# A change to a kernel

A Trainium2 kernel in raw Bass. Each change is traced through the code before it is run; then its result is given, and at the end why.

## The inputs

From the reference program:

~~~python
kernel_name = 'mk_xattn_ffn_d2_seqx_r8_8dd846'
~~~

The reference program's inputs, by name, type and shape:

~~~text
x: float32 [8, 128, 128]
ctx_1024: float32 [8, 77, 128]
L0_ffn_q_w: float32 [128, 128]
L0_ffn_q_b: float32 [128]
L0_ffn_k_w: float32 [128, 64]
L0_ffn_k_b: float32 [64]
L0_ffn_v_w: float32 [128, 64]
L0_ffn_v_b: float32 [64]
L0_ffn_o_w: float32 [128, 128]
L0_ffn_o_b: float32 [128]
L0_ffn_router_w: float32 [128, 8]
L0_ffn_router_b: float32 [8]
L0_ffn_w1: float32 [8, 128, 256]
L0_ffn_b1: float32 [8, 256]
L0_ffn_w2: float32 [8, 256, 128]
L0_ffn_b2: float32 [8, 128]
L1_xattn_w_sim: float32 [384]
L1_xattn_b_sim: float32 [1]
L1_xattn_W_qv: float32 [512, 128]
L1_xattn_b_qv: float32 [128]
L1_ffn_Wr: float32 [8, 128]
L1_ffn_W1: float32 [8, 128, 512]
L1_ffn_b1: float32 [8, 512]
L1_ffn_W2: float32 [8, 512, 128]
L1_ffn_b2: float32 [8, 128]
~~~

## The kernel

This version passes the check below. Parts that the changes do not touch are left out, as marked.

~~~python
import concourse.bass as bass
from concourse import mybir
from contextlib import ExitStack
FP32 = mybir.dt.float32
FP32R = mybir.dt.float32r
BF16 = mybir.dt.bfloat16
U32 = mybir.dt.uint32
ALU = mybir.AluOpType
ACT = mybir.ActivationFunctionType
AX = mybir.AxisListType
P = 128
D = 128
S = 128
# ... lines 14 to 32 left out
GROUPS = 4
# ... lines 34 to 36 left out
FRONT = ((0, 2), (2, 2), (4, 4))
BANK_A, BANK_B = (5, 2, 6), (7, 3, 4)
NFRONT = len(FRONT)
# ... lines 40 to 42 left out
MROWS = P
STACKED = 2
PAIR_OF_ONES = 1.0 + 0x3F80 / 2 ** 23
def build(nc, x, ctx_in, q_w, q_b, k_w, k_b, v_w, v_b, o_w, o_b, router_w, router_b, w1, b1, w2, b2,
          w_sim, b_sim, w_qv, b_qv, wr, fw1, fb1, fw2, fb2, out):
    stack = ExitStack()
    with stack:
# ... lines 50 to 102 left out
        DIAG = MROWS + MUSED
        spare = xn[2][:, :, :].rearrange("p b d -> p (b d)")
        msp = spare.bitcast(BF16)[:, 0:2 * LANES * DIAG].rearrange("p (a c) -> p a c", a=2)
        mT = sb("mT", [MROWS, 2, LANES, S], BF16)
        pair1 = sb("pair1", [P, 1])
        selg = sb("selg", [MROWS, GROUPS, S], BF16)
        selg_m = spare[:, LANES * DIAG:LANES * DIAG + MROWS].rearrange("p (g c) -> p g c", g=GROUPS)
        selg_c = sb("selg_c", [MROWS, GROUPS])
# ... lines 111 to 119 left out
        rbo = sb("rbo", [P, E0])
        b1o = sb("b1o", [P, E0, F0])
        iota = sb("iota", [P, E0])
        lg = sb("lg", [P, BATCH, E0])
        ex = sb("ex", [P, BATCH, E0])
        pb = sb("pb", [P, BATCH, E0])
        lg7 = sb("lg7", [P, BATCH, E1])
        power = sb("power", [P, BATCH])
        eps = sb("eps", [P, 1])
        nil = sb("nil", [P, 1])
        t1 = sb("t1", [P, BATCH])
        t2 = sb("t2", [P, BATCH])
        t3 = sb("t3", [P, BATCH])
        top = sb("top", [P, BATCH, 8])
        topi = sb("topi", [P, BATCH, 8], U32)
        topf = sb("topf", [P, BATCH, 2])
        eq = sb("eq", [P, 2, BATCH, E0])
        comb = sb("comb", [P, BATCH, E0])
        combT = sb("combT", [E0, NHALF, T])
        w1s = sb("w1s", [P, E0, F0 * P + F0])
        w1_hi = sb("w1_hi", [D, E0, F0 * P], FP32R)
        w1_lo = sb("w1_lo", [D, E0, F0 * P], FP32R)
        w2s = sb("w2s", [P, E0 * F0, D])
        b2s = sb("b2s", [E0, D])
        wqv = sb("wqv", [D, 4, D])
        bqv = sb("bqv", [P, D])
        bsim = sb("bsim", [P, 1])
        flat = lambda v: v[:, :, :].rearrange("p h t -> p (h t)")
        x3T, x4T, x4_hi, x4_lo, prT = (flat(v) for v in (xT[2], xT[3], ao_hi, ao2, pT[1]))
        hqT, hhT = flat(qk), flat(res1)
        nbm = sb("nbm", [HALF, len(UNITS)])
        bex = sb("bex", [HALF, len(UNITS), S])
        bsum = sb("bsum", [HALF, len(UNITS)])
        brec = sb("brec", [HALF, len(UNITS)])
        batt = sb("batt", [HALF, len(UNITS), S])
        battc = sb("battc", [P, BATCH])
        hcbar = sb("hcbar", [D, BATCH])
        w14 = xn[1]
        x2b = xn[0]
        wrn = sb("wrn", [E1, D])
        wrT = sb("wrT", [D, E1])
        f1s = sb("f1s", [D, F1 * P])
        f1_hi = sb("f1_hi", [D, F1 * P], FP32R)
        f1_lo = sb("f1_lo", [D, F1 * P], FP32R)
        f2s = sb("f2s", [P, F1, D])
        fb2s = sb("fb2s", [P, D])
        ex7 = sb("ex7", [P, BATCH, E1])
        s7 = sb("s7", [P, BATCH])
        n7 = sb("n7", [P, BATCH])
        p7 = sb("p7", [P, BATCH])
        x3b = xn[2]
        ident = sb("ident", [P, P])
        identb = sb("identb", [P, P], BF16)
        selden = sb("selden", [P, P])
        ones = sb("ones", [P, P])
        NROW = E0 * F0 + F1 + 3 + 1 + 1
        R_FB1, R_SIM, R_OB, R_QK = E0 * F0, E0 * F0 + F1, E0 * F0 + F1 + 3, E0 * F0 + F1 + 4
        rows = sb("rows", [NROW, P])
        cols = sb("cols", [P, NROW])
        ps = stack.enter_context(nc.psum_tensor("ps", [P, 8, 512], FP32))
        scratch_q = nc.dram_tensor("scratch_q", (LAT, TERMS, BATCH * S), BF16, kind="Internal").ap()
        scratch_k = nc.dram_tensor("scratch_k", (LAT, TERMS, BATCH * S), BF16, kind="Internal").ap()
        names = """x_in0 x_in1 x_in2 ctx_in0 ctx_in1 ctx_in2 small_in wr_in qkw_in vw_in w1_in w2_in qv_in f_in
            ident_ok identb_ok selden_ok zero_q zero_q1 zero_k zero_v1 ones_v ones_ok wqk_ok
            cols_ps cols_ok wr_ps wr_ok ctxw_ok w2sq_ok w1_split f1_split woT_ps woT_ok obs_ok rwo_ps rwo_ok w1o_ps w1o_ok b1o_ok
            ln0_var ln1_var ln2_var ln3_var ln0_rstd ln1_rstd ln2_rstd ln3_rstd
            ln0_norm ln1_norm ln2_norm ln3_norm xT0_ps xT1_ps xT2_ps xT3_ps xT0_ok xT1_ok xT2_ok xT3_ok
            ctxT_ps ctxT_ok sc0_ps sc0_max pr0_ok rr0_ok pT0_ps pT0_ok av0_ps x1_ok
            qk_ps part0_ok v_ps v_ok part_ok parts_out1 parts_out2 stack_in1 stack_in2 selqk_ok rows_ps kq_ok qbd_ok
            s1_ps s1_max mrow_in msp_zero msp_ok selm_ok selc_ok selg_ok mT_ps mT_ok s2_ps p_ok av_ps un_ok den_ps ln_ok rden_ok ao_ok
            aohi_ok ao2_ok lg_ps lg_sub ex_ok comb_ok cT_ps cT_ok b2_ps x2_init
            h1_ps gelu_ok h2_ps moe_acc
            sr_ps sr_ok sim_ps sc1_ok sim_sub pr1_ok pn1_ok pT1_ps pT1_ok hq_ps hq_ok hh_ok
            mxT_ps nbm_ok eps_ok power_ok bex_ok batt_ok bT_ps bT_ok hb_ps hb_ok w14_ok x2b_ok qv_ps x3_ok
            x4hi_ok x4lo_ok l7_ps l7_sub ex7_ok p7_ok x3b_ok f1_ps g_ok f2_ps y_ok stored
            dve_step act_step pool_step""".split()
        s = {n: sem(n) for n in names}
        def counter(eng, steps):
            done = [0]
            def did(ins):
                ins.then_inc(steps, 1)
                done[0] += 1
                return done[0]
            def after(n):
                eng.wait_ge(steps, n)
            return did, after
        def halves(h):
            return slice(h * HALF, (h + 1) * HALF)
        def fseqs(u):
            return slice(FRONT[u][0], sum(FRONT[u]))
        def ftoks(u, i=None):
            a, n = FRONT[u]
            return slice(a * S, (a + n) * S) if i is None else slice((a + i) * S, (a + i + 1) * S)
        def front_of(b):
            return next(u for u in range(NFRONT) if b < sum(FRONT[u]))
        def seqs(u):
            return slice(UNITS[u][0], sum(UNITS[u]))
        def toks(u, i=None):
            a, n = UNITS[u]
            return slice(a * S, (a + n) * S) if i is None else slice((a + i) * S, (a + i + 1) * S)
        def through(u, each=1):
            return sum(UNITS[u]) * each
        bank_a, bank_b = (6, 4, 0), (7, 5, 1)
        def sums(k):
            return sum(UNITS[j // E0][1] for j in range(k))
        def wide(t):
            return lambda n: t.unsqueeze(2).to_broadcast([t.shape[0], t.shape[1], n])
        def h1_bank(k, c):
            if k % 2 == 0 or k >= 2 * E0:
                return c
            return (6 if k < E0 else 4) + c
        block = stack.enter_context(nc.Block())
        def stages_of(text):
            found = [w.partition(":") for w in text.split()]
            return [(name, tuple(int(a) for a in args.split(",")) if args else ()) for name, _, args in found]
        plan = stages_of("""
            z_sel:0 z_sel:1 z_wqk z_q:0 z_identb z_mask z_msp z_v:0 z_selg z_den z_q:1 z_v:1 z_v:2 a_q:0 a_q:1 a_q:2 a_q:3 a_v:0 a_v:1 a_k z_const
            warm:20 p1_stats:0 p1_ctx:0 p1_stats:1 p1_norm:0 p1_T:0 warm:4 p1_ctx:1 p1_norm:1 p1_scores:0 p1_T:1 warm:2
            p1_soft:0 p1_pT:0 p1_scores:1 p1_stats:2 p1_av:0 p1_soft:1 p1_ln:0 p1_pT:1 p1_norm:2 p1_norm1:0 setup
            p1_av:1 p1_T2:0 p1_ctx:2 p1_ln:1 p1_qk:0 p1_split:0 p1_T:2 p1_norm1:1 p1_T2:1 p1_v:0
            rows:0 rows:1 p1_qk:1 selg rows:2 rows:3 z_spare
        """)
        LEAD = 6
# ... lines 243 to 254 stand in the diff
            ('den', (2,)): "fold:4 fold:5 w1:3 w1:4",
            ('den', (3,)): "fold:6 fold:7 w1:5",
            ('av', (5, 1)): "w1:6 w1:7 fw1 fb",
            ('s2', (4, 2)): "ctxw:0",
            ('av', (4, 1)): "ctxw:1",
            ('s2', (5, 1)): "ao2:0",
            ('av', (5, 2)): "router:0",
            ('av', (6, 1)): "combine:0",
            ('s2', (7, 0)): "p4_ctx:0",
            ('s2', (7, 2)): "p4_ctx:1",
            ('s2', (7, 3)): "cT:0",
            ('un', (7,)): "m1:0,0,0",
            ('den', (7,)): "m1:0,0,1 b2:0",
        }
        attention = []
        for n in range(-LEAD, steps + 3):
            b, g = n // GROUPS, n % GROUPS
            ahead_b, ahead_g = (n + LEAD) // GROUPS, (n + LEAD) % GROUPS
            if n + LEAD < steps:
                attention.append(("s1", (ahead_b, ahead_g)))
                if ahead_g == GROUPS - 1:
                    attention.append(("msp", (ahead_b,)))
                if ahead_b == 0 and ahead_g == GROUPS - 1:
                    attention.append(("mT", (0,)))
            if 0 <= n < steps:
                attention.append(("s2", (b, g)))
            if n % 2 == 0 and 2 <= n <= steps:
                attention += [("av", (m // GROUPS, m % GROUPS)) for m in (n - 2, n - 1)]
            if g == 0 and b > 0:
                attention.append(("un", (b - 1,)))
            if g == 2 and 0 <= b < BATCH - 1:
                attention += [("mT", (b + 1,)), ("mrow", (b + 1,))]
            if g == 2 and b > 0:
                attention += [("den", (b - 1,)), ("norm", (b - 1,))]
        for stage in attention:
            plan += [stage] + stages_of(meanwhile.get(stage, ""))
        plan += stages_of("""
            m1:0,1,0 gelu:0,0 x2_init:0 acc:0,0 ao2:1 m1:0,1,1 gelu:0,1 m2:0,0 router:1 m1:0,2,0 gelu:0,2
            m1:0,2,1 gelu:0,3 m1:0,3,0 acc:0,1 acc:0,2 m1:0,3,1 m2:0,1 m1:0,4,0 m2:0,2 m1:0,4,1 m2:0,3 gelu:0,4
            combine:1 acc:0,3 m1:0,5,0 m2:0,4 acc:0,4 acc:0,5 m1:0,5,1 m1:0,6,0 x2_init:1 m1:0,6,1 gelu:0,5 cT:1
            m1:0,7,0 m2:0,5 b2:1 m2:0,6 x2b:0 gelu:0,6 m1:0,7,1 acc:0,6 m1:1,0,0 acc:0,7 m1:1,0,1 acc:1,0 gelu:0,7
            gelu:1,0 m1:1,1,0 gelu:1,1 m1:1,1,1 m2:0,7 m2:1,0 gelu:1,2 gelu:1,3 p4_ln:0 acc:1,1 m1:1,2,0 m1:1,2,1
            m1:1,3,0 gelu:1,4 gelu:1,5 m2:1,1 p4_norm:0 m1:1,3,1 m1:1,4,0 m1:1,4,1 m2:1,2 acc:1,2 m1:1,5,0 m2:1,3
            m1:1,5,1 acc:1,3 gelu:1,6 p4_T:0 m2:1,4 acc:1,4 m1:1,6,0 m1:1,6,1 acc:1,5 m1:1,7,0 m2:1,5 m1:1,7,1
            p4_simd:0 m1:2,0,0 m2:1,6 gelu:1,7 p4_sim:0 m1:2,0,1 acc:1,6 m2:1,7 p4_nbm:0 m1:2,1,0 p4_mx:0
            p4_probs:0 gelu:2,0 acc:1,7 m2:2,0 p4_ln:1 p4_exp:0 gelu:2,1 m1:2,1,1 p4_pT:0 m1:2,2,0 m2:2,1 gelu:2,2
            acc:2,0 p4_norm:1 m1:2,2,1 p4_hq:0 gelu:2,3 acc:2,1 p4_hh:0 m1:2,3,0 p4_T:1 gelu:2,4 x2b:1 m1:2,3,1
            m2:2,2 acc:2,2 m1:2,4,0 m1:2,4,1 p4_outd:0 p4_out:0 m1:2,5,0 m2:2,3 m1:2,5,1 acc:2,3 m2:2,4 m1:2,6,0
            gelu:2,5 p5_ln:0 m1:2,6,1 p4_simd:1 gelu:2,6 p4_sim:1 m2:2,5 p4_exp:1 gelu:2,7 m1:2,7,0 p4_mx:1 acc:2,4
            p4_nbm:1 p5_norm:0 p4_probs:1 acc:2,5 acc:2,6 m2:2,6 m1:2,7,1 p5_T:0 p4_pT:1 m2:2,7 acc:2,7 p5_router:0
            p4_ln:2 x2b:2 p4_hh:1 p4_norm:2 p4_hq:1 p5_f1:0,0 p5_f1:0,1 p5_f1:0,2 p4_T:2 p5_exp:0 p4_outd:1
            p4_out:1 p4_sim:2 p4_simd:2 p5_f1:0,3 p5_f2:0,0 p4_exp:2 p5_ln:1 p4_mx:2 p5_f2:0,1 p5_prob:0 p5_T:1
            p5_f2:0,2 p4_pT:2 p5_norm:1 p4_nbm:2 p4_probs:2 p5_router:1 p4_hh:2 p4_hq:2 p5_end:0 p5_exp:1 p5_f2:0,3
            p5_f1:1,0 p4_out:2 p5_f1:1,1 p5_f1:1,2 p5_f1:1,3 p5_T:2 p4_outd:2 p5_ln:2 p5_norm:2 p5_f2:1,0
            p5_router:2 p5_prob:1 p5_f2:1,1 p5_prob:2 p5_exp:2 p5_f1:2,0 p5_end:1 p5_end:2 p5_f1:2,1 p5_f1:2,2
            p5_f1:2,3 p5_f2:2,0 p5_f2:2,1
        """)
        def run(stages):
            for name, args in plan:
                if name in stages:
                    stages[name](*args)
        @block.sync
        def _(sp):
            xv = x.rearrange("b t d -> t b d")
            cv = ctx_in.rearrange("b t d -> t b d")
            for u in range(NFRONT):
                sp.dma_start(x0[:, fseqs(u), :], xv[:, fseqs(u), :]).then_inc(s[f"x_in{u}"], 16)
                sp.dma_start(ctxn[:, fseqs(u), :], cv[:, fseqs(u), :]).then_inc(s[f"ctx_in{u}"], 16)
            sp.dma_start(qw_full[:, :], q_w).then_inc(s["qkw_in"], 16)
            sp.dma_start(wqk[:, LAT:2 * LAT], k_w).then_inc(s["qkw_in"], 16)
            sp.dma_start(wv[:, :], v_w).then_inc(s["vw_in"], 16)
            sp.dma_start(vb[:, :], v_b.partition_broadcast(P)).then_inc(s["vw_in"], 16)
            small = [
                (rows[0:E0 * F0, :], b1.rearrange("e (c p) -> (e c) p", c=F0)),
                (rows[R_FB1:R_FB1 + F1, :], fb1[EID, :].rearrange("(c p) -> c p", c=F1)),
                (rows[R_SIM:R_SIM + 3, :], w_sim.rearrange("(c p) -> c p", c=3)),
                (rows[R_OB:R_OB + 1, :], o_b.rearrange("(a p) -> a p", a=1)),
                (rows[R_QK:R_QK + 1, 0:LAT].rearrange("a (h k) -> a h k", k=KPH),
                 q_b.rearrange("(a h d) -> a h d", a=1, d=HD)[:, :, 0:KPH]),
                (rows[R_QK:R_QK + 1, LAT:2 * LAT], k_b.rearrange("(a p) -> a p", a=1)),
            ]
            for dst, src in small:
                sp.dma_start(dst, src).then_inc(s["small_in"], 16)
            sp.dma_start(bsim[:, :], b_sim.partition_broadcast(P)).then_inc(s["wr_in"], 16)
            sp.dma_start(wrn[:, :], wr).then_inc(s["wr_in"], 16)
            sp.dma_start(wo[:, :], o_w[0:LAT, :]).then_inc(s["w1_in"], 16)
            sp.dma_start(w1s[:, :, 0:F0 * P], w1.rearrange("e p f -> p e f")).then_inc(s["w1_in"], 16)
            sp.dma_start(rw[:, :], router_w).then_inc(s["w1_in"], 16)
            sp.dma_start(rb[:, :], router_b.partition_broadcast(P)).then_inc(s["w1_in"], 16)
# ... lines 344 to 350 stand in the diff
                                 part[0:LAT, q:q + 1, c].to_broadcast([LAT, m, n])).then_inc(s[f"parts_out{u}"], 16)
# ... lines 352 to 357 stand in the diff
                    sp.wait_ge(s["zero_k"], 1)
                else:
                    sp.wait_ge(s["zero_q"], 3)
                    sp.wait_ge(s["qbd_ok"], GROUPS)
                d = slice(c.start - h * T, c.stop - h * T)
                for j in range(LANES):
                    rows_ = slice(ROWS * j, ROWS * j + USED)
                    sq = scratch_q[:, :, c].rearrange("(g j k) r n -> j (k r) g n", g=GROUPS, j=LANES)[j]
# ... lines 366 to 373 stand in the diff
                sp.dma_start(f2s[:, :, :], fw2[EID].rearrange("(c p) d -> p c d", c=F1)).then_inc(s["f_in"], 16)
                sp.dma_start(fb2s[:, :], fb2[EID].partition_broadcast(P)).then_inc(s["f_in"], 16)
            def max_rows(b):
                if b < STACKED:
                    return
                h, i = b // HALF, b % HALF
                sp.wait_ge(s["mT_ok"], b + 1)
                for q in range(PARTS):
                    sp.dma_start(qbd[h][USED + q:USED + q + 1, :, :, i * S:(i + 1) * S],
                                 mT[GROUPS * q:GROUPS * (q + 1), b % 2, :, :]).then_inc(s["mrow_in"], 16)
# ... lines 384 to 390 stand in the diff
            did, after = counter(pool, s["pool_step"])
            a = did(pool.memset(ident[:, :], 0.0))
            after(a)
            pool.affine_select(out=ident[:, :], in_=ident[:, :], compare_op=ALU.not_equal, fill=1.0, base=0,
                               pattern=[[-1, P]], channel_multiplier=1).then_inc(s["ident_ok"], 1)
            pool.memset(eps[:, :], LN_EPS).then_inc(s["eps_ok"], 1)
            def clear(flat):
                n, step = flat.shape[1], 1024
                for i in range(0, n, step):
                    last = pool.memset(flat[:, i:min(n, i + step)], 0)
                return last
            def sel_rows(tile, parts_terms, first):
                a = did(pool.memset(tile.rearrange("p q g c -> p (q g c)").bitcast(U32), 0))
                after(a)
                for q, terms in enumerate(parts_terms):
                    heads = tile[:, q, :, :].rearrange("p g (j c) -> p (g j) c", j=LANES)
                    for r in terms:
                        v = heads[:, :, r:USED:TERMS]
                        last = pool.affine_select(out=v, in_=v, compare_op=ALU.not_equal, fill=1.0, base=-first,
                                                  pattern=[[-KPH, HEADS], [-1, KPH]], channel_multiplier=1)
                last.then_inc(s["selqk_ok"], 1)
            def values(u):
                i, n = FRONT[u][0] % HALF, FRONT[u][1]
                v = vpad[u // 2][:, i:i + n]
                if u < NFRONT - 1:
                    a = did(clear(v.rearrange("p b g j c -> p (b g j c)").bitcast(U32)))
                    after(a)
                else:
                    pool.wait_ge(s["zero_v1"], 2)
                for g in range(GROUPS):
                    last = pool.memset(v[:, :, g, :, 16 + KPH * g:16 + KPH * (g + 1)], 1.0)
                last.then_inc(s["ones_v"], 1)
            def queries(h, a, n):
                for g in range(GROUPS):
                    last = pool.memset(qbd[h][:, g, :, a * S:(a + n) * S].bitcast(U32), 0)
                last.then_inc(s["zero_q"], 1)
            def spare_rows():
                pool.wait_ge(s["qbd_ok"], GROUPS)
                pool.memset(kst[0][0:ROWS, :, T // 2:T].bitcast(FP32), PAIR_OF_ONES).then_inc(s["zero_q"], 1)
            def select(i):
                if i == 0:
                    sel_rows(selk, [(0, 3, 5), (1, 4), (2,)], LAT)
                else:
                    sel_rows(selq, [(0, 1, 2), (3, 4), (5,)], 0)
            def pick_q():
                pool.wait_ge(s["qkw_in"], 32)
                pool.tensor_copy(wqk[:, 0:LAT].rearrange("p (h k) -> p h k", k=KPH),
                                 qw_full[:, :].rearrange("p (h d) -> p h d", d=HD)[:, :, 0:KPH]).then_inc(s["wqk_ok"], 1)
            def ident_b():
                a = did(pool.memset(identb[:, :], 0.0))
                after(a)
                pool.affine_select(out=identb[:, :], in_=identb[:, :], compare_op=ALU.not_equal, fill=1.0, base=0,
                                   pattern=[[-1, P]], channel_multiplier=1).then_inc(s["identb_ok"], 1)
            def group_mask():
                a = did(pool.memset(selg_m[:, :, :], 0.0))
                after(a)
                pool.affine_select(out=selg_m[:, :, :], in_=selg_m[:, :, :], compare_op=ALU.not_equal, fill=1.0, base=0,
                                   pattern=[[-1, GROUPS], [-GROUPS, MROWS // GROUPS]], channel_multiplier=1).then_inc(s["selm_ok"], 1)
            def maxima():
                pool.memset(msp[:, :, :], 0.0).then_inc(s["msp_zero"], 1)
            def group_rows():
                pool.wait_ge(s["selc_ok"], 1)
                pool.tensor_copy(selg[:, :, :], selg_c[:, :].unsqueeze(2).to_broadcast([MROWS, GROUPS, S])).then_inc(s["selg_ok"], 1)
            def denominators():
                for tile, base in ((selden, -16), (selnum, 0)):
                    a = did(pool.memset(tile[:, :], 0.0))
                    after(a)
                    v = tile[:, :].rearrange("p (j x) -> p j x", j=LANES)
                    for lo in (0, 16):
                        last = pool.affine_select(out=v[:, :, lo:lo + 16], in_=v[:, :, lo:lo + 16], compare_op=ALU.not_equal,
                                                  fill=1.0, base=base, pattern=[[-ROWS, LANES], [-1, 16]], channel_multiplier=1)
                last.then_inc(s["selden_ok"], 1)
            def constants():
                pool.memset(power[:, :], -0.5).then_inc(s["power_ok"], 1)
                for e in range(E0):
                    last = pool.memset(iota[:, e:e + 1], float(e))
                last.then_inc(s["power_ok"], 1)
            def split_w1(e):
                w = w1s[:, e, 0:F0 * P]
                pool.wait_ge(s["w1o_ok"], e + 1)
                a = did(pool.tensor_copy(w1_hi[:, e, :], w))
                after(a)
                pool.tensor_tensor(out=w1_lo[:, e, :], in0=w, in1=w1_hi[:, e, :].bitcast(FP32),
                                   op=ALU.subtract).then_inc(s["w1_split"], 1)
            def split_f1():
                pool.wait_ge(s["f_in"], 48)
                a = did(pool.tensor_copy(f1_hi[:, :], f1s[:, :]))
                after(a)
                pool.tensor_tensor(out=f1_lo[:, :], in0=f1s[:, :], in1=f1_hi[:, :].bitcast(FP32),
                                   op=ALU.subtract).then_inc(s["f1_split"], 1)
            def split_max(b):
                pool.wait_ge(s["s1_max"], GROUPS * (b + 1))
                pool.wait_ge(s["msp_zero"], 1)
                if b >= 2:
                    pool.wait_ge(s["mT_ps"], b - 1)
                v = nmax[:, b].rearrange("p g j -> p j g")
                r1 = nres1[:, b].rearrange("p g j -> p j g")
                m = msp[:, b % 2, :].rearrange("p (j c) -> p j c", j=LANES)[:, :, 0:MUSED].rearrange("p j (q g) -> p j q g", g=GROUPS)
                a = did(pool.tensor_copy(m[:, :, 0, :], v))
                after(a)
                a = did(pool.tensor_tensor(out=r1, in0=v, in1=m[:, :, 0, :], op=ALU.subtract))
                after(a)
                a = did(pool.tensor_copy(m[:, :, 1, :], r1))
                after(a)
                pool.tensor_tensor(out=m[:, :, 2, :], in0=r1, in1=m[:, :, 1, :], op=ALU.subtract).then_inc(s["msp_ok"], 1)
            def x2_bias(u):
                pool.wait_ge(s["moe_acc"], sums(E0 * (u + 1)))
                pool.wait_ge(s["qv_in"], 32)
                pool.tensor_tensor(out=x2b[:, seqs(u), :], in0=x2[:, seqs(u), :],
                                   in1=bqv[:, :].unsqueeze(1).to_broadcast([P, UNITS[u][1], D]), op=ALU.add).then_inc(s["x2b_ok"], 1)
            def rstd_of(i, u):
                pool.wait_ge(s[f"ln{i}_var"], u + 1)
                pool.wait_ge(s["power_ok"], 1)
                pool.tensor_tensor(out=rstd[:, i, seqs(u)], in0=veps[:, i, seqs(u)], in1=power[:, seqs(u)],
                                   op=ALU.pow).then_inc(s[f"ln{i}_rstd"], 1)
            run({"z_spare": spare_rows, "z_sel": select, "z_wqk": pick_q, "z_q": lambda u: queries(0, FRONT[u][0], FRONT[u][1]), "z_identb": ident_b,
                 "z_mask": group_mask, "z_msp": maxima, "z_v": values,
                 "z_selg": group_rows, "z_den": denominators, "z_const": constants, "msp": split_max, "w1": split_w1, "fw1": split_f1,
                 "p4_ln": lambda u: rstd_of(2, u), "x2b": x2_bias, "p5_ln": lambda u: rstd_of(3, u)})
        @block.scalar
        def _(act):
            did, after = counter(act, s["act_step"])
            act.preload_act_table_set("natural_log_exp_and_others")
            def rstd_of(i, u):
                act.wait_ge(s[f"ln{i}_var"], u + 1)
                act.wait_ge(s["eps_ok"], 1)
                a = did(act.activation(lnv[:, i, fseqs(u)], mv[:, i, fseqs(u), 1], ACT.Ln, bias=eps[:, 0:1]))
                after(a)
                act.activation(rstd[:, i, fseqs(u)], lnv[:, i, fseqs(u)], ACT.Exp, scale=-0.5).then_inc(s[f"ln{i}_rstd"], 1)
            def xT_of(i, u):
                act.wait_ge(s[f"xT{i}_ps"], u + 1)
                act.activation(flat(xT[i])[:, ftoks(u)], ps[:, BANK_A[u], 0:FRONT[u][1] * S], ACT.Copy).then_inc(s[f"xT{i}_ok"], 1)
            def fill(flat, word):
                act.wait_ge(s["ones_ok"], 3)
                return act.activation(flat, word[:, :].to_broadcast([P, flat.shape[1]]), ACT.Copy)
# ... lines 526 to 539 left out
            def ctx_T(u):
                n = FRONT[u][1]
# ... lines 542 to 544 left out
            def soft0(u):
                a, n = FRONT[u]
# ... lines 547 to 551 left out
            def pT0(u):
                act.wait_ge(s["pT0_ps"], u + 1)
                act.activation(flat(pT[0])[:, ftoks(u)], ps[0:CTX, BANK_A[u], 0:FRONT[u][1] * S], ACT.Copy).then_inc(s["pT0_ok"], 1)
            def qk_part0(u):
                act.wait_ge(s["qk_ps"], u + 1)
                act.wait_ge(s["cols_ok"], 1)
                act.activation(part[:, 0, ftoks(u)], ps[:, BANK_B[u], 0:FRONT[u][1] * S], ACT.Identity,
# ... lines 559 to 562 left out
            def maxT(b):
                act.wait_ge(s["mT_ps"], b + 1)
                if b >= 2:
                    if b - 2 < STACKED:
                        act.wait_ge(s["s2_ps"], GROUPS * (b - 1))
                    else:
                        act.wait_ge(s["mrow_in"], 16 * PARTS * (b - 1 - STACKED))
                r = MUSED if b >= STACKED else MROWS
                act.activation(mT[0:r, b % 2, :, :], ps[0:r, 7, :].rearrange("p (j q) -> p j q", j=LANES), ACT.Copy).then_inc(s["mT_ok"], 1)
            def soft(b, g):
                n = b * GROUPS + g
                act.wait_ge(s["s2_ps"], n + 1)
                if n >= 3:
                    act.wait_ge(s["av_ps"], n - 2)
                act.activation(pexp[:, n % 3, :], ps[:, 2 + n % 2, :], ACT.Exp, scale=KPH ** -0.5).then_inc(s["p_ok"], 1)
            def unnorm(b):
                act.wait_ge(s["av_ps"], GROUPS * (b + 1))
                if b >= 2:
                    act.wait_ge(s["ao_ok"], b - 1)
                act.activation(un[:, b % 2, :], ps[:, 5 + b % 2, 0:S], ACT.Copy).then_inc(s["un_ok"], 1)
            def inverse(b):
                act.wait_ge(s["den_ps"], b + 1)
                if b >= 2:
                    act.wait_ge(s["ao_ok"], b - 1)
                act.activation(rden[:, b % 2, :], ps[:, 4, 0:S], ACT.Ln).then_inc(s["ln_ok"], 1)
                act.wait_ge(s["ln_ok"], b + 1)
                act.activation(rden[:, b % 2, :], rden[:, b % 2, :], ACT.Exp, scale=-1.0).then_inc(s["rden_ok"], 1)
            def high_part(h):
                act.wait_ge(s["ao_ok"], HALF * (h + 1))
# ... lines 592 to 656 left out
            run({"a_q": queries, "a_v": values, "a_k": keys, "setup": setup, "p1_stats": lambda u: rstd_of(0, u), "p1_ctx": ctx_T, "p1_T": lambda u: xT_of(0, u),
                 "p1_soft": soft0, "p1_pT": pT0, "p1_ln": lambda u: rstd_of(1, u), "p1_T2": lambda u: xT_of(1, u),
                 "p1_qk": qk_part0, "p4_ctx": sim0, "mT": maxT, "s2": soft, "un": unnorm, "den": inverse, "oT": wo_T, "fold": fold, "ao2": high_part, "router": router,
# ... lines 660 to 662 left out
        def _(dve):
# ... lines 664 to 681 left out
            def norm_of(i, src, group, u):
                dve.wait_ge(s[f"ln{i}_rstd"], u + 1)
                for b in range(group.start, group.stop):
                    dve.scalar_tensor_tensor(out=xn[i][:, b, :], in0=src[:, b, :], scalar=mv[:, i, b, 0:1],
                                             in1=rstd[:, i, b:b + 1].to_broadcast([P, D]), op0=ALU.subtract,
                                             op1=ALU.mult).then_inc(s[f"ln{i}_norm"], 1)
            def sel_groups():
                dve.wait_ge(s["selm_ok"], 1)
                dve.tensor_reduce(selg_c[:, :], selg_m[:, :, :], axis=AX.X, op=ALU.add).then_inc(s["selc_ok"], 1)
# ... lines 691 to 693 left out
            def ctx_w(h):
                dve.wait_ge(s["ctxT_ok"], NFRONT)
# ... lines 696 to 701 left out
            def scores0(u):
                us, n = fseqs(u), FRONT[u][1]
# ... lines 704 to 706 left out
            def soft0(u):
                us = fseqs(u)
                dve.wait_ge(s["pr0_ok"], sum(FRONT[u]))
                dve.reciprocal(rr[0][:, us], rs[0][:, us]).then_inc(s["rr0_ok"], 1)
            def av0(u):
                a, n = FRONT[u]
# ... lines 713 to 718 left out
            def ln1(u):
                dve.wait_ge(s["x1_ok"], sum(FRONT[u]))
                var_of(1, x1, fseqs(u))
            def split(u):
                c = ftoks(u)
                dve.wait_ge(s["part0_ok"], u + 1)
                for dst in (flat(res1)[:, c], part[:, 1, c]):
                    a = did(dve.scalar_tensor_tensor(out=dst, in0=ps[:, BANK_B[u], 0:FRONT[u][1] * S], scalar=cols[:, R_QK:R_QK + 1],
# ... lines 727 to 730 left out
            def add_v(u):
                a, n = FRONT[u]
# ... lines 733 to 741 left out
            def rows_of(g):
                dve.wait_ge(s["kq_ok"], g + 1)
                dve.wait_ge(s["zero_q"], 1)
                for j in range(LANES):
                    r = slice(ROWS * j, ROWS * (j + 1))
                    last = dve.tensor_copy(qbd[0][r, g, j, 0:FRONT[0][1] * S], kst[0][r, g, T // 2:T])
                last.then_inc(s["qbd_ok"], 1)
            def s1(b, g):
                n = b * GROUPS + g
                dve.wait_ge(s["s1_ps"], n + 1)
                dve.tensor_reduce(nmax[:, b, g, :], ps[:, n % 2, :].rearrange("p (j t) -> p j t", t=S), axis=AX.X,
                                  op=ALU.max, negate=True).then_inc(s["s1_max"], 1)
            def norm(b):
                h, i = b // HALF, b % HALF
                dve.wait_ge(s["rden_ok"], b + 1)
                dve.tensor_tensor(out=aoT[:, h, i * S:(i + 1) * S], in0=ps[:, 4, S:2 * S], in1=rden[:, b % 2, :],
                                  op=ALU.mult).then_inc(s["ao_ok"], 1)
# ... lines 759 to 779 left out
            def logits(hs, bank, h, bias, psum_ready, sub_done, neg, lg):
# ... lines 781 to 785 left out
                else:
                    a = did(dve.tensor_tensor(out=pb[:, hs, :], in0=v, in1=bias[:, :].unsqueeze(1).to_broadcast([P, HALF, E0]), op=ALU.add))
# ... lines 788 to 794 left out
            def combine(h):
# ... lines 796 to 817 left out
                for k in range(2):
                    a = did(dve.tensor_tensor(out=eq[:, k, hs, :], in0=iota[:, :].unsqueeze(1).to_broadcast([P, HALF, E0]),
# ... lines 820 to 829 left out
            def x2_start(h):
                hs = halves(h)
                dve.wait_ge(s["av_ps"], GROUPS * BATCH)
# ... lines 833 to 924 left out
            run({"p1_stats": stats0, "ctxw": ctx_w, "p1_scores": scores0, "p1_soft": soft0, "p1_av": av0, "p1_ln": ln1,
                 "p1_norm": lambda u: norm_of(0, x0, fseqs(u), u), "p1_norm1": lambda u: norm_of(1, x1, fseqs(u), u),
                 "p1_split": split, "p1_v": add_v, "selg": sel_groups, "s1": s1, "norm": norm, "oT": wo_T, "fr": router_fold, "fb": bias_fold, "ao2": low_part, "router": router, "combine": combine, "x2_init": x2_start, "rows": rows_of,
                 "acc": acc, "p4_ln": ln2, "p4_norm": lambda u: norm_of(2, x2, seqs(u), u), "p4_simd": sim, "p4_nbm": nbmax,
                 "p4_probs": probs1, "p4_hh": products, "p4_outd": p4_out, "p5_ln": ln3,
                 "p5_norm": lambda u: norm_of(3, x3, seqs(u), u), "p5_router": router1, "p5_prob": prob7, "p5_end": last_add})
        @block.tensor
        def _(pe):
# ... lines 933 to 946 left out
            def to_T(i, u):
                a, n = FRONT[u]
# ... lines 949 to 953 left out
            def ctx_T(u):
                a, n = FRONT[u]
# ... lines 956 to 960 left out
            def scores0(u):
                a, n = FRONT[u]
                pe.wait_ge(s["xT0_ok"], u + 1)
                pe.wait_ge(s["ctxT_ok"], u + 1)
                for m in range(n):
                    last = mm(ps[:, BANK_B[u], m * CTX:(m + 1) * CTX], flat(xT[0])[:, ftoks(u, m)], ctxT[:, a + m, :])
                last.then_inc(s["sc0_ps"], 1)
            def pT0(u):
                a, n = FRONT[u]
                for m in range(n):
                    pe.wait_ge(s["pr0_ok"], a + m + 1)
                    last = nc.tensor.transpose(ps[0:CTX, BANK_A[u], m * S:(m + 1) * S], pr[0][:, a + m, :], ident[:, :])
                last.then_inc(s["pT0_ps"], 1)
            def av0(u):
                a, n = FRONT[u]
                pe.wait_ge(s["pr0_ok"], a + n)
                pe.wait_ge(s["pT0_ok"], u + 1)
                for m in range(n):
                    last = mm(ps[:, BANK_B[u], m * D:(m + 1) * D], flat(pT[0])[:, ftoks(u, m)], ctxn[:, a + m, :])
                last.then_inc(s["av0_ps"], 1)
            def qkv(u):
                a, n = FRONT[u]
                pe.wait_ge(s["xT1_ok"], u + 1)
                pe.wait_ge(s["wqk_ok"], 1)
                pe.wait_ge(s["x1_ok"], a + n)
                mm(ps[:, BANK_B[u], 0:n * S], wqk[:, :], flat(xT[1])[:, ftoks(u)]).then_inc(s["qk_ps"], 1)
                pe.wait_ge(s["vw_in"], 32)
                for m in range(n):
                    last = mm(ps[:, BANK_A[u], m * LAT:(m + 1) * LAT], flat(xT[1])[:, ftoks(u, m)], wv[:, :])
                last.then_inc(s["v_ps"], 1)
            def cols_of(b):
                return slice((b % HALF) * S, (b % HALF + 1) * S)
            def rows_of(g):
                pe.wait_ge(s["part_ok"], 1)
                pe.wait_ge(s["selqk_ok"], 2)
                if g == 0:
                    pe.wait_ge(s["wr_ok"], 1)
                elif g == GROUPS - 1:
                    pe.wait_ge(s["v_ok"], 1)
                n = FRONT[0][1] * S
                for sel, lo in ((selk, 0), (selq, n)):
                    for q in range(PARTS):
                        last = mm(ps[:, ROW_BANKS[g], lo:lo + n], sel[:, q, g, :], part[:, q, 0:n], q == 0, q == PARTS - 1)
                last.then_inc(s["rows_ps"], 1)
            def s1(b, g):
                n, h, u = b * GROUPS + g, b // HALF, front_of(b)
                if u:
                    pe.wait_ge(s[f"stack_in{u}"], 16 * 2 * LANES)
                else:
                    pe.wait_ge(s["kq_ok"], g + 1)
                    pe.wait_ge(s["qbd_ok"], g + 1)
                if n >= 2:
                    pe.wait_ge(s["s1_max"], n - 1)
                for j in range(LANES):
                    last = mm(ps[:, n % 2, j * S:(j + 1) * S], qbd[h][:, g, j, cols_of(b)], kst[h][:, g, cols_of(b)])
                last.then_inc(s["s1_ps"], 1)
            def maxT(b):
                pe.wait_ge(s["msp_ok"], b + 1)
                pe.wait_ge(s["identb_ok"], 1)
                pe.wait_ge(s["mT_ok"] if b else s["kq_ok"], b or GROUPS)
                for j in range(LANES):
                    dst = ps[:, 7, j * S:(j + 1) * S]
                    if b >= STACKED:
                        last = mm(dst[0:MUSED], msp[:, b % 2, DIAG * j:DIAG * j + MUSED], identb[:, :])
                    else:
                        last = mm(dst, msp[:, b % 2, MROWS * j:MROWS * (j + 1)], identb[:, :])
                last.then_inc(s["mT_ps"], 1)
            def s2(b, g):
                n, h = b * GROUPS + g, b // HALF
                if b >= STACKED:
                    pe.wait_ge(s["mrow_in"], 16 * PARTS * (b + 1 - STACKED))
                else:
                    pe.wait_ge(s["mT_ok"], b + 1)
                    pe.wait_ge(s["selg_ok"], 1)
                if n >= 2:
                    pe.wait_ge(s["p_ok"], n - 1)
                else:
                    pe.wait_ge(s["v_ok"] if n == 0 else s["part_ok"], 2)
                dst = ps[:, 2 + n % 2, :].rearrange("p (j q) -> p j q", j=LANES)
                keys, queries = kst[h][:, g, cols_of(b)], qbd[h][:, g, :, cols_of(b)]
                if b >= STACKED:
                    mm(dst, keys, queries).then_inc(s["s2_ps"], 1)
                else:
                    mm(dst, keys, queries, True, False)
                    mm(dst, selg[:, g, :], mT[:, b % 2, :, :], False, True).then_inc(s["s2_ps"], 1)
            def av(b, g):
                n, h = b * GROUPS + g, b // HALF
                pe.wait_ge(s["p_ok"], n + 1)
                pe.wait_ge(s["v_ok"], front_of(b) + 1)
                if g == 0 and b >= 2:
                    pe.wait_ge(s["un_ok"], b - 1)
                elif g == 0:
                    pe.wait_ge(s["v_ok"] if b else s["kq_ok"], NFRONT if b else GROUPS)
                for j in range(LANES):
                    last = mm(ps[ROWS * j:ROWS * (j + 1), 5 + b % 2, 0:S], vpad[h][:, b % HALF, g, j, :],
                              pexp[:, n % 3, j * S:(j + 1) * S], start=g == 0, stop=g == GROUPS - 1)
                last.then_inc(s["av_ps"], 1)
            def den(b):
                pe.wait_ge(s["un_ok"], b + 1)
                pe.wait_ge(s["selden_ok"], 1)
                pe.wait_ge(s["ao_ok"] if b else s["rwo_ok"], b or 1)
                if 1 <= b <= HALF:
                    pe.wait_ge(s["w1o_ok"], 2 * b)
                elif b > HALF:
                    pe.wait_ge(s["lg_sub"], 1)
                mm(ps[:, 4, 0:S], selden[:, :], un[:, b % 2, :])
                mm(ps[:, 4, S:2 * S], selnum[:, :], un[:, b % 2, :]).then_inc(s["den_ps"], 1)
            def wo_T():
                pe.wait_ge(s["w1_in"], 64)
                pe.wait_ge(s["part_ok"], NFRONT)
                nc.tensor.transpose(ps[:, 4, 0:LAT], wo[:, :], ident[0:LAT, 0:LAT]).then_inc(s["woT_ps"], 1)
            def router_fold():
                pe.wait_ge(s["woT_ok"], 1)
                pe.wait_ge(s["obs_ok"], 1)
                mm(ps[:, 4, 0:E0], woT[:, :, :, :, :].rearrange("p j a g v -> p (j a g v)"), rw[:, :])
                mm(ps[:, 4, E0:2 * E0], obs[:, :], rw[:, :]).then_inc(s["rwo_ps"], 1)
            def fold(e):
                if e % 2:
                    pe.wait_ge(s["w1o_ok"], e)
                else:
                    pe.wait_ge(s["ao_ok"], e // 2 + 1)
                n = F0 * P
                mm(ps[:, 4, 0:n], woT[:, :, :, :, :].rearrange("p j a g v -> p (j a g v)"), w1s[:, e, 0:n])
                for c in range(F0):
                    last = mm(ps[:, 4, n + c:n + c + 1], w1s[:, e, c * P:(c + 1) * P], cols[:, R_OB:R_OB + 1])
                last.then_inc(s["w1o_ps"], 1)
            def router(h):
                pe.wait_ge(s["ao_ok"], BATCH if h else HALF + 1)
                for n in range(HALF):
                    last = mm(ps[:, 4, n * E0:(n + 1) * E0], aoT[:, h, n * S:(n + 1) * S], rwo[:, :])
                last.then_inc(s["lg_ps"], 1)
            def comb_T(h):
                pe.wait_ge(s["comb_ok"], h + 1)
                if h:
                    pe.wait_ge(s["lg_sub"], NHALF)
                else:
                    pe.wait_ge(s["mT_ok"], BATCH)
                for n in range(HALF):
                    last = nc.tensor.transpose(ps[0:E0, (7, 4)[h], n * S:(n + 1) * S], comb[:, h * HALF + n, :], ident[:, :])
                last.then_inc(s["cT_ps"], 1)
            def bias2(h):
                pe.wait_ge(s["cT_ok"], h + 1)
                pe.wait_ge(s["w2_in"], 32)
                pe.wait_ge(s["x2_init"] if h else s["un_ok"], h or BATCH - 1)
# ... lines 1105 to 1111 left out
            def m1(u, e, c):
# ... lines 1113 to 1117 left out
                elif k == 1:
                    pe.wait_ge(s["un_ok"], BATCH)
# ... lines 1120 to 1129 left out
            def m2(u, e):
                k = u * E0 + e
                pe.wait_ge(s["gelu_ok"], F0 * (k + 1))
                if k < 2:
                    pe.wait_ge(s["p_ok"], GROUPS * BATCH)
# ... lines 1135 to 1141 left out
            def sim0(h):
                pe.wait_ge(s["w2sq_ok"], 1)
                pe.wait_ge(s["ctxT_ok"], NFRONT)
                pe.wait_ge(s["s1_max"], GROUPS * BATCH)
# ... lines 1146 to 1221 left out
            run({"warm": warm, "setup": setup, "p1_ctx": ctx_T, "p1_T": lambda u: to_T(0, u), "p1_scores": scores0, "p1_pT": pT0, "p1_av": av0,
                 "p1_T2": lambda u: to_T(1, u), "p1_qk": qkv, "s1": s1, "mT": maxT, "s2": s2, "av": av,
# ... lines 1224 to 1249 left out
~~~

## The check

Each version is built for the chip and then run in the instruction-level simulator with its race detector on. The run must end, and the outputs must be finite and agree with the reference within bounds. A version can fail by a data race, a semaphore race, a deadlock, NaN or inf, wrong values, a read of memory that it has not written, or a refusal by the build. The simulator fills memory that was never written with NaN and refuses most reads of bytes that still belong to an earlier tile.

## Change 1, to the kernel above

~~~diff
--- before.py
+++ after.py
@@ -243,12 +243,12 @@
         steps = BATCH * GROUPS
         meanwhile = {
             ('s1', (0, 1)): "p1_split:1 p1_scores:2",
-            ('s1', (0, 3)): "p1_parts:1 p1_soft:2 p1_pT:2",
+            ('s1', (0, 3)): "p1_parts:1 stacks:1 stacks:1 p1_soft:2 p1_pT:2",
             ('s1', (1, 0)): "p1_v:1 p1_av:2",
             ('s2', (0, 0)): "p1_ln:2",
             ('s2', (0, 1)): "p1_norm1:2 p1_T2:2",
             ('s2', (0, 2)): "p1_qk:2 p1_split:2",
-            ('s2', (0, 3)): "p1_parts:2 p1_v:2",
+            ('s2', (0, 3)): "p1_parts:2 stacks:2 late stacks:2 late p1_v:2",
             ('s2', (1, 1)): "oT fr",
             ('den', (0,)): "fold:0 fold:1 w1:0",
             ('den', (1,)): "fold:2 fold:3 w1:1 w1:2",
@@ -344,7 +344,7 @@
             sp.dma_start(w2s[:, :, :], w2.rearrange("e (c p) d -> p (e c) d", c=F0)).then_inc(s["w2_in"], 16)
             sp.dma_start(b2s[:, :], b2).then_inc(s["w2_in"], 16)
             def parts(u):
-                h, c, n = u // 2, ftoks(u), FRONT[u][1] * S
+                c, n = ftoks(u), FRONT[u][1] * S
                 sp.wait_ge(s["part_ok"], u + 1)
                 for q, r, m in Q_RUNS:
                     sp.dma_start(scratch_q[:, r:r + m, c],
@@ -352,6 +352,8 @@
                 for q, r, m in K_RUNS:
                     sp.dma_start(scratch_k[:, r:r + m, c],
                                  part[LAT:2 * LAT, q:q + m, c]).then_inc(s[f"parts_out{u}"], 16)
+            def stacks(u):
+                h, c = u // 2, ftoks(u)
                 sp.wait_ge(s[f"parts_out{u}"], 16 * (len(Q_RUNS) + len(K_RUNS)))
                 if h:
                     sp.wait_ge(s["zero_q1"], GROUPS)
@@ -366,8 +368,7 @@
                     sk = scratch_k[:, :, c].rearrange("(g j k) r n -> j (k r) g n", g=GROUPS, j=LANES)[j]
                     sp.dma_start(kst[h][rows_, :, d], sk).then_inc(s[f"stack_in{u}"], 16)
                     sp.dma_start(qbd[h][rows_, :, j, d], sq).then_inc(s[f"stack_in{u}"], 16)
-                if u < NFRONT - 1:
-                    return
+            def late_weights():
                 sp.dma_start(wqv[:, :, :], w_qv.rearrange("(k p) d -> p k d", k=4)).then_inc(s["qv_in"], 16)
                 sp.dma_start(bqv[:, :], b_qv.partition_broadcast(P)).then_inc(s["qv_in"], 16)
                 sp.dma_start(f1s[:, :], fw1[EID]).then_inc(s["f_in"], 16)
@@ -384,7 +385,7 @@
             def store(u):
                 sp.wait_ge(s["y_ok"], through(u))
                 sp.dma_start(out.rearrange("b t d -> t b d")[:, seqs(u), :], y[:, seqs(u), :]).then_inc(s["stored"], 16)
-            run({"p1_parts": parts, "mrow": max_rows, "p5_end": store})
+            run({"p1_parts": parts, "stacks": stacks, "late": late_weights, "mrow": max_rows, "p5_end": store})
             sp.wait_ge(s["stored"], 16 * len(UNITS))
         @block.gpsimd
         def _(pool):
~~~

### Trace

1. The hunks in order.
 - Hunk 1, plan: the entry after `('s1', (0, 3))` becomes `p1_parts:1 stacks:1 stacks:1 p1_soft:2 p1_pT:2`. The entry after `('s2', (0, 3))` becomes `p1_parts:2 stacks:2 late stacks:2 late p1_v:2`. New stage names are `stacks` and `late`, each listed twice per occasion.
 - Hunk 2: `parts(u)` drops `h` and keeps `c`, `n`. It touches `part`, `scratch_q`, `scratch_k`, `parts_out{u}`.
 - Hunk 3: the second half of `parts` becomes `stacks(u)` with its own `h, c`. It touches `kst[h]`, `qbd[h]`, `zero_*`, `qbd_ok`, `stack_in{u}`.
 - Hunk 4: the early return goes and the tail becomes `late_weights()`. It touches `wqv`, `bqv`, `f1s`, `f2s`, `fb2s`, `qv_in`, `f_in`.
 - Hunk 5: the sync `run` gains both names.

2. Parsing. `stages_of` splits on blanks and partitions on ":". `late` gives `("late", ())`, and `stages[name](*args)` then calls `late_weights()` with no argument. `stacks:1` gives `("stacks", (1,))`. `run` iterates the whole plan and skips only names not in its dict; it removes no repeats. So the sync engine executes: parts(1), stacks(1), stacks(1), then later parts(2), stacks(2), late, stacks(2), late. Other engines have neither name in the dicts that are printed in full, and their order is unaffected.

3. Names after the split. `parts` uses `c`, `n`, `q`, `r`, `m`; the printed destination and source lines contain no `h`. `stacks` uses `h` in `if h:`, in `d` and in `kst[h]`, and `c` in `d` and the scratch slices; both are computed. `late_weights` uses `EID`, `F1` and tensors of the enclosing scope. Nothing is left undefined.

4. Is the read of scratch after its write still ordered? `stacks` opens with `sp.wait_ge(s[f"parts_out{u}"], 16 * (len(Q_RUNS) + len(K_RUNS)))`, which is the full increment of all the writing DMAs of that u, and `parts(u)` occurs once in the plan for each u. That closes for both trips of `stacks`.

5. First trip of `stacks(1)`. FRONT[1] = (2, 2), so c = 256..512, h = 0, and with T = 512 (halves of four sequences of 128) d = 256..512. The waits are `zero_q` >= 3 and `qbd_ok` >= GROUPS = 4. These cover the pool's `spare_rows` memset of `kst[0][0:ROWS, :, T // 2:T]`, the third `zero_q` increment, and the vector copies that read `kst[0][r, g, T // 2:T]`. For j = 0..3 the queue gets `sp.dma_start(kst[h][rows_, :, d], sk)` and `sp.dma_start(qbd[h][rows_, :, j, d], sq)`. That is 2 * LANES = 8 DMAs and 128 on `stack_in1`. LANES = 4 follows from 512 columns per bank in slices of S = 128.

6. Second trip of `stacks(1)`. What does it wait for? `parts_out1`, `zero_q` and `qbd_ok` again, all already at their values, so every wait passes at once. No line waits on `stack_in1` in the sync program. The same eight DMAs then go out: j = 0 writes `kst[0]` rows 0..USED, columns 256..512, all g, exactly the bytes of the first trip's j = 0. The two writes carry the same data, yet they are two accesses to the same SBUF bytes.

7. Does the shared SP queue order these two writes? The Trainium skill's DMA page states that two DMAs through the same engine are not ordered in their writes: a later descriptor may finish writing before an earlier one, and the only ordering an author has is the completion semaphore. Between first and second writes of `kst[0]` there is no such wait. Seven other DMAs lie between them on the queue, but issue order is not completion order. The suspicion stands: write against write, unordered.

8. The reader. For b = 2, `front_of(2)` = 1, and the tensor engine does `pe.wait_ge(s[f"stack_in{u}"], 16 * 2 * LANES)`, i.e. `stack_in1` >= 128. Total increments are now 256. The matmul then reads `qbd[0][:, g, j, 256:384]` and `kst[0][:, g, 256:384]`. If the first 128 come from trip one, trip two's eight DMAs are still to land, and no line holds them back from the read: write against read, unordered. If some come from trip two, trip one may be unfinished at 128, which is the case the same DMA page warns of when DMAs in flight share a semaphore. So the wait can be met by different increments, a semaphore fault beside the data fault.
 Could something else order trip two before the matmul? The other printed waits of `s1` are `s1_max`, a vector count that covers earlier scores only. Nothing closes it.

9. Middle and last trips: `stacks(2)`. c = 512..1024, h = 1, d = 0..512, wait on `zero_q1` >= 4 and `zero_k` >= 1, then eight DMAs to `kst[1]` and `qbd[1]` and 128 on `stack_in2`; then `late`, then all again with total 256. The tensor engine reads from b = 4 after `stack_in2` >= 128. It is the same pattern with wider columns.
 `max_rows(b)` writes rows `USED + q` of `qbd[h]`; the stack rows at j = 0 end at USED, so for j = 0 they are disjoint. The other lanes start at ROWS * j; with PARTS = 3 rows after USED and the passing check relying on the gap, this pair is not altered by the diff.

10. `late` twice. `wqv`, `bqv` give `qv_in` 64 instead of 32; `f1s`, `f2s`, `fb2s` give `f_in` 96 instead of 48. The pool's `x2_bias` waits `qv_in` >= 32 and reads `bqv`; `split_f1` waits `f_in` >= 48 and reads `f1s`. Both can proceed while the second loads are in flight, so the same two faults recur there, later in the program.

11. Deadlock and values. All waits are `wait_ge`, so extra increments block none. Every rewrite carries the same bytes, so finite values would likely agree if no check looked at ordering. Space and operand legality are unchanged, since no tensor is added and each DMA existed before.

12. Weighing. The repeated stage gives overlapping DMA writes to `kst[0]` and `qbd[0]` with no semaphore between them, present on every schedule and met as soon as the second `stacks(1)` is issued. The ambiguous `stack_in1` >= 128 wait is met later, when the scores of b = 2 reach the tensor engine. Even if the writes were somehow taken as queue-ordered, the tensor read would still race with the second set. The forecast is a failure by data race on the stacked key and query tiles, with a semaphore race on `stack_in1` as the nearest alternative.

Verdict before the run: it fails with a data race (chance of passing: 4 in 100).

### Result

The version failed with a data race.

~~~text
RaceCondition: Single-core race (core 0)
WRITE(kst0) without proper synchronization with prior op WRITE(kst0) that updates stack_in1 to 16, but this WRITE only waited on stack_in1 >= 0. Both are SDMA packets (numbered per (queue, engine) ring, over the whole run, in the order their producers registered them): prior is packets on HWDGE queue of SP (qSPDynamicHW) engines 0,1,2,3,4,5,6,7,8,9,10,11 (#30 on engine 0); current is packets on HWDGE queue of SP (qSPDynamicHW) engines 0,1,2,3,4,5,6,7,8,9,10,11 (#38 on engine 0): same ring (engine 0), but no packet from #30 up to (not including) #38 carries DMB or WB, and a bit on the later pac [cut]
Prior Instruction I-86 :  SP DMACopy wait:S[qbd_ok]>=4 out=[dt.bfloat16@kst0_set+256:[[2048, 24], [512, 4], [1, 256]]] in=[dt.bfloat16@scratch_k_set+256:[[1024, 24], [98304, 4], [1, 256]]] queue=qSPDynamicHW mode=Copy oob_is_err=True cce_op=AluOpType.bypass single_packet=False ant_dge_precooked=True  update:S[stack_in1]+=16
Current Instruction I-97 :  SP DMACopy wait:S[qbd_ok]>=4 out=[dt.bfloat16@kst0_set+256:[[2048, 24], [512, 4], [1, 256]]] in=[dt.bfloat16@scratch_k_set+256:[[1024, 24], [98304, 4], [1, 256]]] queue=qSPDynamicHW mode=Copy oob_is_err=True cce_op=AluOpType.bypass single_packet=False ant_dge_precooked=True  update:S[stack_in1]+=16
~~~

## Trying a fix

Steps 6 and 7 found it: I-86 and I-97 are the j = 0 `kst[0]` load of the two `stacks:1` trips, packets #30 and #38 on engine 0, eight apart. The message is cut after that. Each `stacks` and `late` entry must stand once.

~~~diff
--- before.py
+++ after.py
@@ -244,10 +244,10 @@
         meanwhile = {
             ('s1', (0, 1)): "p1_split:1 p1_scores:2",
-            ('s1', (0, 3)): "p1_parts:1 stacks:1 stacks:1 p1_soft:2 p1_pT:2",
+            ('s1', (0, 3)): "p1_parts:1 stacks:1 p1_soft:2 p1_pT:2",
             ('s1', (1, 0)): "p1_v:1 p1_av:2",
             ('s2', (0, 0)): "p1_ln:2",
             ('s2', (0, 1)): "p1_norm1:2 p1_T2:2",
             ('s2', (0, 2)): "p1_qk:2 p1_split:2",
-            ('s2', (0, 3)): "p1_parts:2 stacks:2 late stacks:2 late p1_v:2",
+            ('s2', (0, 3)): "p1_parts:2 stacks:2 late p1_v:2",
             ('s2', (1, 1)): "oT fr",
             ('den', (0,)): "fold:0 fold:1 w1:0",
~~~

Each stage runs once, so `stack_in1` and `stack_in2` end at 128, `qv_in` at 32 and `f_in` at 48, the counts their printed readers wait for. The sync engine issues the passing version's DMAs in the same order, and the split into three functions stays. No tile or wait is added. The remaining risk is a left-out line that uses the new stage names, which is unlikely. Chance of passing: 97 in 100.

The patched version passed the check.

The run confirms both edits together; the patched version was not run on a chip. They cure the fault and add no order: the second writes are gone. Only the repeats are given up, and the split into `parts`, `stacks` and `late` stays. The message concerned only `stacks:1`. No run tested the second edit alone, so the need for it rests on steps 9 and 10. The printed plan lines show no further repeat to mend.

## Why change 1 failed

The deciding rule is that of the Trainium skill's DMA page: descriptors of one ring start in order, but that does not order a write after an earlier write; the order that a kernel author has is a wait on the earlier write's completion semaphore. Before the change the stack loads stood inside `parts`, which the plan lists once for u = 1 and once for u = 2, so no stack load was issued twice.

On a chip (not run) the duplicate writes carry equal bytes, but the reader is exposed. `stack_in1` >= 128 was meant as the full total, which is 256 with the repeat. The message shows 12 engines, so by the DMA page 4 counts per DMA arrive at once. If all 16 DMAs use 12, that gives 64, and the wait then needs only 64 more, fewer than the 96 counts that the first trip's engines owe. The matmul can therefore read stale bytes.

The trace in hindsight. Steps 6 and 7 decided it, and both hold: the second trip's waits are already met, and a shared queue does not order the writes.

Step 2's "their order is unaffected" also covers the scalar and tensor dictionaries, which are partly left out. Step 4's "once in the plan for each u" holds for u = 1 and 2 only; no printed entry lists `p1_parts:0`. Step 9's "relying on the gap" rests on left-out constants and the passing code. Step 11's "would likely agree" is a guess that leaves out the early reader of step 8.

The failing run settles the write pair only. The `stack_in1` wait of step 8 and the doubled `late` loads of step 10 were not reported.

To carry over. When a DMA stage is split out and listed in a plan, count how often each entry runs: a repeated stage that writes the same bytes needs a wait on the first trip's completion before the second, and its readers must either wait for the count of both trips or be done before the second.
